# A change to a kernel

A Trainium2 kernel in Tile. Each change is traced through the code before it is run; then its result is given, and at the end why.

## The inputs

From the reference program:

~~~python
kernel_name = 'mk_gnn_resnorm_d1_gnn_r8_b42399'
_drawn_inputs = setup_inputs
def setup_inputs(seed: int=0):
    np.random.seed(seed)
    _w = jnp.asarray
    def _rec_inputs():
        import jax
        import jax.numpy as jnp
        _gk = jax.random.key(seed)
        x = -0.000202 + 1 * jax.random.normal(jax.random.fold_in(_gk, 1), (12500, 128), jnp.float32)
        _s = jax.random.randint(jax.random.fold_in(_gk, 2), (200000,), 0, 12500, jnp.int32)
        _d = jax.random.randint(jax.random.fold_in(_gk, 3), (200000,), 0, 12500, jnp.int32)
        _loop = jnp.arange(12500, dtype=jnp.int32)
        src = jnp.concatenate([_s, _d, _loop])
        dst = jnp.concatenate([_d, _s, _loop])
        _o = jnp.argsort(dst, stable=True)
        src = src[_o]
        dst = dst[_o]
        return (x, src, dst)
    x, src, dst = _rec_inputs()
    def _L0_gnn_setup():
        import jax, jax.numpy as jnp
        import numpy as np
        N_NODES = 6250
        N_EDGES = 100000
        IN_FEAT = 128
        OUT_FEAT = 128
        key = jax.random.key(seed)
        ks = jax.random.split(key, 9)
        s = 1.0 / np.sqrt(IN_FEAT)
        return {'x': jax.random.normal(ks[0], (N_NODES, IN_FEAT), dtype=jnp.float32), 'src': jax.random.randint(ks[1], (N_EDGES,), 0, N_NODES), 'dst': jax.random.randint(ks[2], (N_EDGES,), 0, N_NODES), 'W1': jax.random.uniform(ks[3], (IN_FEAT, OUT_FEAT), jnp.float32, -s, s), 'b1': jax.random.uniform(ks[4], (OUT_FEAT,), jnp.float32, -s, s), 'W2': jax.random.uniform(ks[5], (OUT_FEAT, 1), jnp.float32, -s, s), 'b2': jax.random.uniform(ks[6], (1,), jnp.float32, -s, s), 'W4': jax.random.uniform(ks[7], (IN_FEAT, OUT_FEAT), jnp.float32, -s, s), 'b4': jax.random.uniform(ks[8], (OUT_FEAT,), jnp.float32, -s, s)}
    _L0_gnn_all = _L0_gnn_setup()
    _L0_gnn_in = {k: v for k, v in _L0_gnn_all.items() if k in ('W1', 'b1', 'W2', 'b2', 'W4', 'b4')}
    del _L0_gnn_all
    return {'x': x, 'src': src, 'dst': dst, 'L0_gnn_W1': _L0_gnn_in['W1'], 'L0_gnn_b1': _L0_gnn_in['b1'], 'L0_gnn_W2': _L0_gnn_in['W2'], 'L0_gnn_b2': _L0_gnn_in['b2'], 'L0_gnn_W4': _L0_gnn_in['W4'], 'L0_gnn_b4': _L0_gnn_in['b4']}
def setup_inputs(seed=0):
    import zlib
    import numpy as np
    out = dict(_drawn_inputs(seed))
    spreads = {}
    factors = {'L0_gnn_b1': 26.638}
    for name, (base, spread) in spreads.items():
        noise = np.random.default_rng([zlib.crc32(name.encode()), seed]).standard_normal(out[name].shape)
        drawn = base * np.exp(spread * noise) if base else spread * noise
        out[name] = jnp.asarray(drawn.astype(out[name].dtype))
    for name, factor in factors.items():
        out[name] = (out[name] * factor).astype(out[name].dtype)
    return out
~~~

## The kernel

This version passes the check below. Parts that the changes do not touch are left out, as marked.

~~~python
from contextlib import ExitStack, contextmanager
import concourse.bass as bass
import concourse.tile as tile
from concourse import mybir
from concourse.bass import IndirectOffsetOnAxis, ds
from concourse.masks import make_identity
from concourse._compat import with_exitstack
F32 = mybir.dt.float32
BF16 = mybir.dt.bfloat16
F16 = mybir.dt.float16
I32 = mybir.dt.int32
U16 = mybir.dt.uint16
AF = mybir.ActivationFunctionType
OP = mybir.AluOpType
AX = mybir.AxisListType
SP = mybir.EngineType.SP
IN_ORDER = {mybir.EngineType.PE, mybir.EngineType.DVE, mybir.EngineType.Activation}
P = 128
D = 128
K = 8
J = K // 2
# ... lines 22 to 35 stand in the diff
LB = 5
NH = 4
NX = NH // 2
FIRST = P // K
# ... lines 40 to 50 stand in the diff
LEADS = tuple(range(8))
OPENING = ((0,), (1, 7), (2, 6), (3, 5), (4,))
NU = 4
BP = J * P
RW = BP + HK
# ... lines 56 to 65 stand in the diff
BPL = BL // 2
# ... lines 67 to 75 stand in the diff
@with_exitstack
def gnn_resnorm(
    ctx: ExitStack,
# ... lines 79 to 84 left out
    W2: bass.AP,
# ... lines 86 to 89 left out
):
    nc = tc.nc
    N = x.shape[0]
    E = src.shape[0]
    E1 = PLAIN * BE
    NS = PLAIN - (E1 - E) // CE
    NF = PLAIN + (E - E1) // CE
    TAIL = E - E1 - (NF - PLAIN) * CE
    NK = NS // SUB
# ... lines 99 to 105 stand in the diff
    while n0 < N:
        t = max(1, (N - n0) // P)
        p_ = min(P, (N - n0) // t)
        chunks.append((n0, p_, t))
        n0 += p_ * t
    const = ctx.enter_context(tc.tile_pool(name="const", bufs=1))
    dram = ctx.enter_context(tc.tile_pool(name="dram", bufs=1, space=bass.MemoryType.DRAM))
    z = dram.tile([N, 2 * D], F32, name="z")
    ep = ctx.enter_context(tc.tile_pool(name="edges", bufs=1))
    pp = ctx.enter_context(tc.tile_pool(name="placed", bufs=2))
    sets = [(s0, min(S2, NS - s0), min(S2, NF - s0)) for s0 in range(PLAIN, NS, S2)]
    placed = {0: (const.tile([P, K, PLAIN], I32, name="src0"),
                  const.tile([P, K, PLAIN], BF16, name="rel0"), None)}
# ... lines 119 to 126 left out
    def load(i):
# ... lines 128 to 131 left out
        dp = ep.tile([P, 1], I32, name="dp")
# ... lines 133 to 144 left out
        with nc.allow_non_contiguous_dma(reason="each block's and each part's first dst"):
            for h in range(LISTS):
                at = slice(h * S2, h * S2 + n)
                nc.sync.dma_start(bb[at], bass.AP(
                    tensor=dst.tensor, offset=dst.offset + e0, ap=[[SUB * CE, n // SUB], [0, SUB], [1, 1]]))
                nc.sync.dma_start(dp[at], bass.AP(
                    tensor=dst.tensor, offset=dst.offset + e0, ap=[[CE, n], [1, 1]]))
        return es, ed, bb, dp
# ... lines 153 to 163 stand in the diff
    base_r = early(NS, I32)[0:1, :]
    x2_buf = [early(D) for _ in range(W0)]
    for t in x2_buf:
        nc.vector.memset(t, 0.0)
    def load_bases(c0, c1):
        e0, step = (c0 * BE, BE) if c0 < PLAIN else (E1, CE)
        with nc.allow_non_contiguous_dma(reason="each part's first dst"):
            nc.sync.dma_start(base_r[:, c0:c1], bass.AP(
                tensor=dst.tensor, offset=dst.offset + e0, ap=[[0, 1], [step, c1 - c0]]))
# ... lines 173 to 187 left out
    load_bases(PLAIN, NS)
    wni = const.tile([P, 2, D], F32, name="wni")
    wneg = wni[:, 0, :]
    ident = wni[:, 1, :]
    make_identity(nc, ident)
    rows = {}
    for name, v in (("w2_r", W2), ("b4_r", b4)):
        rows[name] = const.tile([P, D], F32, name=name)
        nc.sync.dma_start(
            rows[name], bass.AP(tensor=v.tensor, offset=v.offset, ap=[[0, P], [1, D]]))
# ... lines 198 to 203 stand in the diff
    ident_b = const.tile([P, P], BF16, name="ident_b")
    iota_row = const.tile([P, P], F32, name="iota_row")
    nc.gpsimd.iota(iota_row, pattern=[[1, P]], base=0, channel_multiplier=0,
                   allow_small_or_imprecise_dtypes=True)
    iota_p = const.tile([P, 1], F32, name="iota_p")
    nc.gpsimd.iota(iota_p, pattern=[[0, 1]], base=0, channel_multiplier=1,
                   allow_small_or_imprecise_dtypes=True)
    lag = const.tile([P, P], F32, name="lag")
# ... lines 212 to 223 left out
    for i, t in enumerate(terms):
        at = slice(i * HALF // 2, i * HALF // 2 + 1)
        nc.vector.tensor_copy(b4_t[at], t[at])
        nc.vector.memset(third[at], 1.0)
    eps_c = const.tile([P, 1], F32, name="eps_c")
    nc.vector.memset(eps_c, EPS)
    ones_r = const.tile([1, P], F32, name="ones_r")
    nc.vector.memset(ones_r, 1.0)
    cps = ctx.enter_context(tc.tile_pool(name="ps_c", bufs=1, space=bass.MemoryType.PSUM))
    fix = cps.tile([P, 512], F32, name="fix")
# ... lines 234 to 239 stand in the diff
    assert BE <= NO * RW
    y2_buf = [const.tile([P, D], F32, name=f"y2{i}") for i in range(2 * NY)]
    for i, t in enumerate(y2_buf):
        nc.vector.memset(t, 0.0)
        for h in range(SUB) if i < NY else (1,):
            nc.sync.dma_start(t[h * HALF + SW:h * HALF + SW + 1, :], b1.rearrange("(o d) -> o d", o=1))
    away = const.tile([P, 1], F32, name="away")
    mine = const.tile([P, 1], F32, name="mine")
    less = const.tile([P, 1], F32, name="less")
    shy = const.tile([P, PLAIN // SUB], F32, name="shy")
# ... lines 250 to 254 left out
    def constants():
# ... lines 256 to 262 left out
        nc.vector.tensor_scalar(mine, half, float(SW), None, op0=OP.is_lt)
# ... lines 264 to 269 left out
        nc.vector.tensor_scalar(node_c, iota_p, float(HT), None, op0=OP.mult)
# ... lines 271 to 276 left out
        nc.vector.tensor_scalar(area_c, iota_row[:, :HR], -float(AREA), float(HR * AREA),
                                op0=OP.mult, op1=OP.add)
        return nodes, (apart, most, area_c)
    wxh_all = const.tile([P, 2 * SUB * HQ, AW], F32, name="wxh")
    wxh_buf = [wxh_all[:, i * SUB * HQ:(i + 1) * SUB * HQ, :] for i in range(2)]
    xT_all = const.tile([P, HX, HK], F32, name="xT")
    xT_flat = xT_all.rearrange("p j e -> p (j e)")
    xT_buf = [xT_flat[:, i * G * P:(i + 1) * G * P].rearrange("p (g e) -> p g e", e=P)
              for i in range(2)]
    wxe_buf = [xT_flat[:, 2 * G * P + i * K * AW:2 * G * P + (i + 1) * K * AW]
               .rearrange("p (k d) -> p k d", d=AW) for i in range(2)]
# ... lines 288 to 294 stand in the diff
    def pairs(s):
        return J if s < NF else JT
    def slots(s):
# ... lines 298 to 314 left out
    def gather(s):
        (src_i, _, _), i = set_of(s)
        for k in slots(s):
# ... lines 318 to 322 left out
            if s < NH and 0 <= at < len(table_steps):
                waits.append((table_steps[at], mybir.DependencyClass.Sync))
            if k == 0 and s in paced:
                waits.append((paced[s], mybir.DependencyClass.Sync))
# ... lines 327 to 330 left out
            gathers.append(ins)
    base_b = const.tile([1, NK], I32, name="base_b")
    base_f = early(NS)[0:1, :]
    first_c = xT_flat[:, late_at:late_at + NS]
    base_c = xT_flat[:, late_at + NS:late_at + 2 * NS].rearrange("p (b h) -> p b h", h=SUB)
    base_cs = base_c.rearrange("p b h -> p (b h)")
# ... lines 337 to 343 stand in the diff
        b0, b1_ = c0 // SUB, c1 // SUB
        nc.vector.tensor_scalar(base_b[:, b0:b1_], base_r[:, c0:c1:SUB], float(N - WB), None,
                                op0=OP.min)
        nc.vector.tensor_scalar(first_b[:, c0:c1], base_r[:, c0:c1], float(N - SW), None,
                                op0=OP.min)
        nc.vector.tensor_copy(base_f[:, c0:c1], base_r[:, c0:c1])
        pb = ps.tile([P, 2 * P * G], F32, name="px")[:, :c1 - c0]
        nc.tensor.matmul(pb, ones_r, base_f[:, c0:c1], start=True, stop=True)
        first = first_c[:, c0:c1]
# ... lines 353 to 383 left out
        pt = ps.tile([P, 2 * P * G], F32, name="px")[:, :n]
# ... lines 385 to 388 left out
    def place_first_dst(s0, m, ps, t):
# ... lines 390 to 397 left out
        nc.scalar.activation(placed[0][1][:, :, s0:s0 + m], r, AF.Copy)
        check(r, WB)
        check(o, SW)
    def place(i, scratch, es, ed, bb, dp):
        s0, n, full = sets[i]
        rows = [slice(0, P)] if full == S2 else [slice(h * S2, h * S2 + full) for h in range(LISTS)]
        lists = [slice(h * S2, h * S2 + n) for h in range(LISTS)]
        apart, most, area_c = hot_c
        v = nc.vector
# ... lines 407 to 413 stand in the diff
        v.tensor_sub(c[:, 2:3], dp, c[:, 2:3])
# ... lines 415 to 421 stand in the diff
                                   op0=OP.add, op1=OP.add)
        yield "s"
        t = ep.tile([P, WL], F32, name="et")
        nc.scalar.activation(t[:, :HL], ed[:, :HL], AF.Identity, scale=float(BIG), bias=c[:, 0:1])
        left = ep.tile([P, WL], F32, name="ew")
        nc.scalar.activation(left[:, :HL], ed[:, :HL], AF.Identity, scale=float(STEP), bias=c[:, 17:18])
        v.memset(left[:, HL:], 0.0)
        loop = float((NOT - 1) * BIG)
        v.tensor_scalar(t[:, HL:], t[:, HL - 1:HL], -loop, None, op0=OP.add)
        v.tensor_scalar(es[:, HL:], ed[:, HL - 1:HL], float(N - 1), None, op0=OP.min)
        C = -(-HL // 2)
# ... lines 433 to 478 left out
        free = ep.tile([P, WL], F32, name="ew")
        hs = free.bitcast(I32)[:, :2 * HKL].rearrange("p (a m) -> p a m", m=HKL)
        low, high = hs[:, 0, :], hs[:, 1, :]
        v.tensor_tensor(
            high.rearrange("p (r e) -> p r e", e=HE), tops,
            area_c.rearrange("p (r o) -> p r o", o=1).to_broadcast([P, HR, HE]), op=OP.subtract)
        hi = free.bitcast(F16)[:, -HKL:]
        hd = ep.tile([P, P * G], F32, name="eq").bitcast(BF16)
        near, far = hd[:, :HK].rearrange("p (l m) -> p l m", l=LISTS), hd[:, HK:HK + HKL]
        v.tensor_scalar(low, high, HOT - 1, None, op0=OP.bitwise_and)
        v.tensor_copy(hi, low)
        v.tensor_scalar(high, high, HOT.bit_length(), (1 << 13) - 1,
                        op0=OP.logical_shift_right, op1=OP.bitwise_and)
# ... lines 492 to 500 stand in the diff
        for q in range(HQ):
            nc.tensor.matmul(pt[:, q, :], hd[:, q * P:(q + 1) * P], ident_b, start=True, stop=True)
        yield "c"
        for q in range(HQ):
            for h in range(LISTS):
                a, e = max(h * HKL - q * P, 0), min((h + 1) * HKL - q * P, P)
                if a < e:
                    nc.scalar.activation(hrel[a:e, :, q], pt[a:e, q, h * S2:(h + 1) * S2], AF.Copy)
        hot_s = dram.tile([HR // RG, S2, LISTS, RG * HE], F16, name=f"hot_s{i}")
        rows_d = dram.tile([S2, RW], BF16, name=f"off_d{i}")
        for h, at in enumerate(lists):
            nc.sync.dma_start(hot_s[:, :n, h, :].rearrange("g p e -> p g e"),
                              hi[at].rearrange("p (g e) -> p g e", e=RG * HE))
            nc.sync.dma_start(
                rows_d[:n, BP:].rearrange("p (l m) -> p l m", l=LISTS)[:, h, :], far[at])
        hots[s0] = hot_s, hrel, n
        yield "s"
# ... lines 518 to 529 stand in the diff
            v.tensor_scalar(mark, mark, -1.0, 1.0, op0=OP.mult, op1=OP.add)
            if j:
                v.tensor_copy(odd[:, :1], c[:, 5:6])
            else:
                v.memset(odd[:, :1], 0.0)
            v.tensor_tensor_scan(odd[:, 1:], mark, keep, c[:, 5:6] if j else 0.0,
                                 op0=OP.mult, op1=OP.add)
            v.tensor_copy(c[:, 5:6], odd[:, m:])
            v.scalar_tensor_tensor(mark, mark, 0.0, odd[:, :m], op0=OP.is_equal, op1=OP.mult,
                                   accum_out=c[:, 6 + j:7 + j])
            v.tensor_add(keep, keep, mark)
            v.scalar_tensor_tensor(w[:, at], t[:, at], float((2 * NOT - 1) * BIG), keep,
                                   op0=OP.min, op1=OP.mult)
            v.tensor_scalar(out_, keep, -1.0, 1.0, op0=OP.mult, op1=OP.add)
            v.tensor_tensor_scan(count, out_, most.to_broadcast([P, m]),
# ... lines 545 to 554 stand in the diff
        v.tensor_add(c[:, 16:17], c[:, 16:17], c[:, 4:5])
        v.tensor_add(c[:, 16:17], c[:, 16:17], c[:, 15:16])
        for r in rows:
            v.tensor_scalar(b[r, 1:2], c[r, 4:5], -1.0, float(WL - BL), op0=OP.mult, op1=OP.add)
# ... lines 559 to 572 stand in the diff
                        op0=OP.logical_shift_right, op1=OP.bitwise_and)
        to = to.rearrange("p (e h) -> p e h", h=2)
        off = ep.tile([P, P * G], F32, name="eq").bitcast(BF16)[:, :BPL]
        nc.scalar.activation(off, to[:, :, 0], AF.Identity, bias=c[:, 1:2])
        for h, at in enumerate(lists):
            nc.sync.dma_start(rows_d[:n, h * BPL:(h + 1) * BPL], off[at])
        yield "k"
        t = ep.tile([P, WL], F32, name="ew")
        nc.scalar.activation(t[:, :BPL], to[:, :, 0], AF.Identity, bias=c[:, 2:3])
        v.tensor_scalar(t[:, BPL:BL], to[:, :, 1], float(NOT), None, op0=OP.is_ge)
# ... lines 583 to 590 left out
        for e, to in ((ends, src_i), (t[:, :BL].rearrange("p (h e) -> p h e", h=2), rel)):
# ... lines 592 to 596 left out
            to = to.rearrange("p (h l k) s -> p h l k s", h=2, l=LISTS)
# ... lines 598 to 603 left out
    with tc.manual_schedule(engines={SP}), tc.tile_pool(name="work", bufs=2) as wp, tc.tile_pool(
        name="ps_y", bufs=2, space=bass.MemoryType.PSUM
    ) as ps_y, tc.tile_pool(
        name="ps_l", bufs=1, space=bass.MemoryType.PSUM
    ) as ps_l:
        parts, blocks = {}, {}
        carry = [None]
        batch = []
        ready = []
        xTs = []
# ... lines 614 to 619 stand in the diff
            turn_y[0] += 1
            if turn_y[0] % 3 == 0:
                return pz.rearrange("p (g d) -> p g d", d=D)
            return ps_y.tile([P, G, D], F32, name="y")
        def wide():
            return ps_l.tile([P, 2 * P * G], F32, name="px")
        def turning():
# ... lines 627 to 633 stand in the diff
                g = at.stop - g0
                for j in range(g0, at.stop):
                    pe = nc.tensor.transpose(px[:, j, :np_], xt[:np_, j, :], ident[:np_, :np_])
                table_steps.append(pe)
                xT = next_xT()
                nc.scalar.activation(xT[:, :g, :np_], px[:, at, :np_], AF.Copy)
                py = y_tile()[:np_, :g]
                for j in range(g):
                    pe = nc.tensor.matmul(py[:, j, :], xT[:, j, :np_], wts[:, 0, :],
# ... lines 643 to 650 left out
        def after(instructions):
            with ExitStack() as stack:
                for i in instructions:
                    stack.enter_context(tc.issue_after(i.ins))
                yield
        def load_block(b):
            base = nc.values_load(base_b[0:1, b:b + 1], engines=[SP], min_val=0, max_val=N - WB,
                                  skip_runtime_bounds_check_because="base_b is at most N - WB")
            xw = wp.tile([P, D], F32, name="xw", bufs=5)
            nc.sync.dma_start(xw[:WB], x[ds(base, WB), :])
# ... lines 661 to 666 stand in the diff
                    first_b[0:1, b * SUB + h:b * SUB + h + 1], engines=[SP], min_val=0, max_val=N - SW,
                    skip_runtime_bounds_check_because="first_b is at most N - SW")
                rows = z[ds(first, SW), :D] if b >= W0 else x[ds(first, SW), :]
                to = y2b if h and b * SUB >= PLAIN else x2
                nc.sync.dma_start(to[h * HALF:h * HALF + SW, :], rows)
            if b * SUB >= PLAIN:
                (_, _, rows_d), i = set_of(b * SUB)
                to_all = wp.tile([P, RW], BF16, name="to_all")
# ... lines 675 to 685 left out
        def window(b):
            d = blocks[b]
            pw = turning()
# ... lines 689 to 694 left out
            pw = turning()
# ... lines 696 to 703 left out
        def load_dst(b):
            for h in range(SUB):
                nc.sync.dma_start(
                    ring(b)[h * HALF:(h + 1) * HALF].bitcast(I32),
                    bass.AP(tensor=dst.tensor, offset=dst.offset + (b * SUB + h) * BE,
                            ap=[[0, HALF], [1, BE]]))
        def plain_one_hots(b):
            oh = ring(b)
            for h in range(SUB):
# ... lines 713 to 732 stand in the diff
            for k0 in range(0, K if s < PLAIN else J, J):
                if s < NH:
                    spread_x(s, k0, copy_x(turn_x(s, k0)))
                    continue
                y = y_tile() if s < PLAIN - 1 else ps_y.tile([P, G, D], F32, name="y")
                d["y"].append(y)
                for j in range(J if s < PLAIN else pairs(s)):
                    nc.tensor.matmul(y[:, j, :], d["oh"][:, (k0 + j) * P:(k0 + j + 1) * P],
                                     y_of(s), start=True, stop=True)
        def turn_x(s, k0):
            px = turning().rearrange("p (k e) -> p k e", e=P)
# ... lines 744 to 746 left out
        def copy_x(px):
            xT = next_xT()
# ... lines 749 to 755 left out
                nc.tensor.matmul(y[:, j, :], d["oh"][:, (k0 + j) * P:(k0 + j + 1) * P],
                                 y_of(s), start=True, stop=False)
# ... lines 758 to 768 left out
        def logits(s):
            zs = rows_of(s)
            lg = parts[s]["lg"] = wp.tile([P, K, 1], F32, name="lg")
# ... lines 772 to 804 left out
        def gate_sums(s):
            wx = wx_of(s)
# ... lines 807 to 811 left out
        def weigh(s):
            zs = rows_of(s)
            if s < PLAIN:
                wx = wx_of(s)
# ... lines 816 to 820 left out
            wx = wx_of(s)[:, :, :D]
            if s < NF:
                xs = zs[:, :KV, D:]
                w, wx = w[:, :KV], wx[:, :KV]
            else:
                xs, w, wx = filled(zs[:, :, D:], s), filled(w, s), filled(wx, s)
            nc.vector.tensor_tensor(wx, xs, w.to_broadcast(list(xs.shape)), op=OP.mult)
        def weigh_rest(s):
            if s < NF:
                wx = wx_of(s)
                for k in range(KV, K):
                    nc.scalar.activation(wx[:, k, :D], rows_of(s)[:, k, D:], AF.Copy,
                                         scale=wx[:, k, D:D + 1])
# ... lines 834 to 836 left out
        newest = [None]
# ... lines 838 to 856 left out
        def hot_tiles(f, x=0):
# ... lines 858 to 860 left out
            for t in range(HT):
                nc.scalar.activation(of[:, t, :], hot_src[:, i % NU, :w], AF.Abs,
                                     bias=nodes[:, t:t + 1])
            nc.scalar.activation(of, of, AF.Relu, scale=-1.0, bias=1.0)
        def hot_products(f, x=0, pd=None):
# ... lines 866 to 872 left out
            to = pd.rearrange("p (m r e) -> p r m e", r=RG, e=HE)
# ... lines 874 to 878 left out
        def hot_out(f, pd):
            i0, g, i1, i = f
            pd = pd.rearrange("p (m l e) -> p m l e", l=LISTS, e=RG * HE)
            to = xT_all.rearrange("p j (l m) -> p j l m", l=LISTS)
            x = g * RG * HE
            a = i0
            while a < i1:
                j = (a - PLAIN) % HX
                m = min(i1 - a, HX - j)
                nc.scalar.activation(to[:, j:j + m, :, x:x + RG * HE], pd[:, a - i0:a - i0 + m], AF.Copy)
                a += m
        def tables():
            for r in range(0, HR, RG):
# ... lines 892 to 931 stand in the diff
            nc.vector.tensor_tensor(
                d["owh"], iota_f.to_broadcast([P, n, WB]),
                hrel[:, j:j + SUB, :].rearrange("p j (q o) -> p (j q) o", o=1).to_broadcast([P, n, WB]),
                op=OP.is_equal)
        def shift(b):
            sh = blocks[b]["sh"] = wp.tile([P, WB], F32, name="sh")
# ... lines 938 to 958 left out
        def add_up(s, halves=(0, 1)):
# ... lines 960 to 964 left out
            wx = wx_of(s)
# ... lines 966 to 971 left out
        def terms_of(s):
            wx = wx_of(s).rearrange("p (h k) d -> p k h d", h=2)
# ... lines 974 to 1007 left out
        def root():
            for sd, mv, of in rooted:
                m = len(of)
                nc.vector.reciprocal(sd[:WB, :m], sd[:WB, :m])
                ready.extend((base, vb[:WB], mv[:WB, j, 0:1], sd[:WB, j:j + 1])
                             for j, (base, vb) in enumerate(of))
            rooted.clear()
        def normalize(b):
            root()
            d = blocks.pop(b)
            mine = d["own"]
            nc.vector.tensor_sub(mine, mine, d["a"][:WB, :D])
            if not batch:
                batch.append((wp.tile([P, LB, 2], F32, name="mv"), []))
            mv, of = batch[0]
            i = len(of)
            v = wp.tile([P, D], F32, name="v", bufs=LB + 1)
            nc.vector.scalar_tensor_tensor(
                v[:WB], d["u"], d["deg"], mine, op0=OP.mult, op1=OP.add)
            st = wp.tile([P, nc.vector.BN_STATS_DIM], F32, name="st")
            nc.vector.bn_stats(st[:WB], v[:WB])
            nc.vector.bn_aggr(mv[:WB, i, :], st[:WB])
            of.append((d["base"], v))
            left = NK - 1 - b
            if len(of) == LB or left < 3:
                m = len(of)
                sd = wp.tile([P, LB], F32, name="sd")
                nc.scalar.activation(sd[:WB, :m], mv[:WB, :m, 1], AF.Sqrt, bias=eps_c[:WB])
                rooted.append((sd, mv, of))
                batch.clear()
            if left < 3:
                root()
            for _ in range(min(1 if left >= 12 else 3, len(ready))):
                base, vb, mean, rstd = ready.pop(0)
                o = wp.tile([P, D], F32, name="o", bufs=2)
                nc.vector.tensor_scalar(o[:WB], vb, mean, rstd, op0=OP.subtract, op1=OP.mult)
                nc.sync.dma_start(out[ds(base, WB), :], o[:WB])
            assert left or not ready
        def fetch(b):
            if b < NK:
# ... lines 1048 to 1070 left out
        where = [lambda: ps_l.tile([P, P * G], F32, name="pa")]
        steps = [place(0, lambda: where[0](), *loaded), "k"]
        def advance(kinds, n=1):
            for _ in range(n):
                if steps[0] is None or steps[1] not in kinds:
                    return
                steps[1] = next(steps[0], None)
                if steps[1] is None:
                    steps[0] = None
# ... lines 1080 to 1082 left out
        rest_of = fetches[len(LEADS):]
        tiled = []
        def tiles_of(group):
            x = 0
            for f in group:
                hot_tiles(f, x)
                tiled.append((f, x))
                x += (f[2] - f[0]) * EP
        def products_of_tiles():
            bank = None
            for f, x in tiled:
                bank, pd = hot_products(f, x, bank)
                opened.append((f, pd))
# ... lines 1096 to 1102 stand in the diff
        def spend(kinds, most=NS):
            while most and credit[0] > 0 and steps[0] is not None and steps[1] in kinds:
                credit[0] -= cost[steps[1]]
                advance(kinds)
                most -= 1
        def early_part(s):
            b, h = divmod(s, SUB)
            if s == 8:
                tables()
            credit[0] = min(credit[0] + 5.5, 5.5) if s < PLAIN - 5 else 200.0
            if s == PLAIN - 4:
                credit[0] = 200.0
# ... lines 1115 to 1121 stand in the diff
                    fetch(b + 2)
                if NY <= b + 1 < W0:
                    window(b + 1)
            elif b and b + 3 < PLAIN // SUB:
# ... lines 1126 to 1131 stand in the diff
            spend("c")
            logits(s)
            ends.append(newest[0])
# ... lines 1135 to 1138 left out
            if s + 1 < NH:
                parts[s + 1]["y"] = []
                spread_x(s + 1, 0, copied.pop())
                xT = copy_x(turn_x(s + 1, J))
# ... lines 1143 to 1145 left out
                if s + 2 < NH:
                    px = turn_x(s + 2, 0)
# ... lines 1148 to 1151 left out
            if tiled:
                products_of_tiles()
            advance("p")
            gate_sums(s)
# ... lines 1156 to 1163 stand in the diff
                normalize(b - 2)
            spend("ksmz")
            if h == 0 and b + 1 < PLAIN // SUB:
                plain_one_hots(b + 1)
# ... lines 1168 to 1175 stand in the diff
            groups.append(fetches[i:i + len(group)])
            for f in groups[-1]:
                last = next((j for j, of in enumerate(groups) if any(e[3] == f[3] - NU for e in of)), -1)
                firsts.setdefault(PLAIN - 9 + last + 1, []).append(f)
# ... lines 1180 to 1199 left out
        where[0] = wide
        with after(done[9]):
            for b in range(NY):
# ... lines 1203 to 1206 left out
        with tc.manual_schedule(engines=IN_ORDER):
            for s in range(PLAIN):
                early_part(s)
# ... lines 1210 to 1215 stand in the diff
                if PLAIN + AHEAD <= s + 3 < NS:
                    paced[s + 3] = newest[0]
# ... lines 1218 to 1224 stand in the diff
                i, loaded = edges.pop(s)
# ... lines 1226 to 1284 stand in the diff
                part(s)
    bad_i = const.tile([P, 1], I32, name="bad_i")
    with tc.tile_pool(name="post_ps", bufs=1, space=bass.MemoryType.PSUM) as pps:
        one = const.tile([P, 1], F32, name="one")
        nc.vector.tensor_reduce(one, bad, AX.X, OP.max)
        pb = pps.tile([P, P], F32, name="pb2")
        nc.tensor.transpose(pb, one.to_broadcast([P, P]), ident)
# ... lines 1292 to 1296 left out
def any_dst(tc, x, out, src, dst, wneg, wts, b1, W2, b2_c, b4, b4_r, ident, iota_row, iota_p, eps_c):
    nc = tc.nc
    N = x.shape[0]
    E = src.shape[0]
    NT = -(-N // P)
    NF = N // P
    NR = (NT + 1) * P
# ... lines 1304 to 1306 left out
    with tc.tile_pool(name="g_dram", bufs=1, space=bass.MemoryType.DRAM) as dram:
        z = dram.tile([NR, 2 * D], F32, name="z")
        acc = dram.tile([NR, AW], F32, name="acc")
        with tc.tile_pool(name="g_pre", bufs=1) as ep:
            ZW = 3 * AW
# ... lines 1312 to 1314 left out
            for c in range(0, NR // P * AW, ZW):
                c1 = min(c + ZW, NR // P * AW)
# ... lines 1317 to 1320 left out
        with tc.tile_pool(name="g_tab", bufs=2) as tp, tc.tile_pool(
            name="g_tab_ps", bufs=2, space=bass.MemoryType.PSUM
        ) as tps:
            for t0, nt, n in groups:
# ... lines 1325 to 1331 left out
                for j in range(nt):
                    px = tps.tile([P, P], F32, name="gpx")
                    nc.tensor.transpose(px[:, :n], xs[:n, j, :], ident[:n, :n])
                    xT = tp.tile([P, P], F32, name="gxT")
# ... lines 1336 to 1340 left out
        with tc.tile_pool(name="gen1", bufs=1) as g1, tc.tile_pool(
            name="gen", bufs=2
        ) as gp, tc.tile_pool(name="gen_ps", bufs=2, space=bass.MemoryType.PSUM) as gps:
# ... lines 1344 to 1348 left out
            w2_r = g1.tile([P, D], F32, name="w2_r")
# ... lines 1350 to 1352 left out
            def block(e0, n_k, n_p):
# ... lines 1354 to 1362 left out
                for k, n in enumerate([n_p] * n_k):
# ... lines 1364 to 1373 left out
                    lg = gp.tile([P, 1], F32, name="glg")
# ... lines 1375 to 1393 left out
                    nc.vector.scalar_tensor_tensor(
                        e[:n, :n], same[:n, :n], 1.0, lower[:n, :n], op0=OP.mult, op1=OP.mult,
                        accum_out=c[:n, 0:1])
# ... lines 1397 to 1399 left out
                    to = gp.tile([P, 1], I32, name="gto")
# ... lines 1401 to 1411 left out
        with tc.tile_pool(name="g_fin", bufs=2) as fp, tc.tile_pool(
            name="g_fin_ps", bufs=2, space=bass.MemoryType.PSUM
        ) as fps:
            for t0, nt, n in groups:
                for j in range(nt):
# ... lines 1417 to 1421 left out
                    px = fps.tile([P, P], F32, name="fpx")
                    nc.tensor.transpose(px[:, :n], xs[:n], ident[:n, :n])
                    xT = fp.tile([P, P], F32, name="fxT")
# ... lines 1425 to 1438 left out
                    mv = fp.tile([P, 2], F32, name="fmv")
                    nc.vector.bn_aggr(mv[:n], st[:n])
                    sd = fp.tile([P, 1], F32, name="fsd")
# ... lines 1442 to 1448 left out
def kernel(**inputs):
# ... lines 1450 to 1454 left out
    for name in _INS:
        a = _np.ascontiguousarray(inputs[name])
        arrays[f"in_{name}_dram"] = a
        args.append(nc.dram_tensor(f"in_{name}_dram", a.shape, mybir.dt.from_np(a.dtype), kind="ExternalInput").ap())
    shape = tuple(inputs['x'].shape)
    args.append(nc.dram_tensor("out_0_dram", shape, F32, kind="ExternalOutput").ap())
# ... lines 1461 to 1464 left out
~~~

## The check

Each version is built for the chip and then run in the instruction-level simulator with its race detector on. The run must end, and the outputs must be finite and agree with the reference within bounds. A version can fail by a data race, a semaphore race, a deadlock, NaN or inf, wrong values, a read of memory that it has not written, or a refusal by the build. The simulator fills memory that was never written with NaN and refuses most reads of bytes that still belong to an earlier tile. Tile gives a tile its slot at its first write; tiles of one tag take their slots in the order in which the code first writes them, while other ready work may be reordered; a deadlock over slots is found when the kernel is built.

## Change 1, to the kernel above

~~~diff
--- before.py
+++ after.py
@@ -22,14 +22,15 @@
 KV = 4
 BE = K * P
 SUB = 2
-WB = 96
-SW = 48
+WB = 104
+SW = 56
+LW = 32
 HALF = 64
 AW = 130
 G = 4
 TC = 8
 TG = 7
-NZ = 7
+NZ = 6
 NW = 4
 EW = NW - 1
 AHEAD = 4
@@ -40,11 +41,11 @@
 MORE = 2
 PLAIN = FIRST + MORE
 HS = 16
-HR = 24
+HR = 32
 HT = 2
 HB = 8
-HX = HB + SUB
-RG = 3
+HX = HB + 1
+RG = 4
 HK = HR * HS
 HQ = HK // P
 HOT = P * HT
@@ -56,10 +57,9 @@
 NO = 2
 NY = 3
 W0 = 3
-LAST = 121
 LISTS = 2
 S2 = P // LISTS
-CE = 1402
+CE = 1532
 HL = CE // LISTS
 WL = HL + 1
 BL = BE // LISTS
@@ -67,9 +67,10 @@
 HE = HS // LISTS
 HKL = HR * HE
 PM = 53
-BIG = 1 << 16
+BIG = 1 << 14
 STEP = (PM + 1) * HOT
-AREA = SW * STEP
+AREA = LW * STEP
+MOVES = 9
 TAKEN = -float(1 << 26)
 NOT = P
 EPS = 1e-5
@@ -99,7 +100,8 @@
     JT = -(-TAIL // (2 * P))
     assert HOT == 256 and PM == 53 and (HR + 1) * AREA < 1 << 24 and CE % LISTS == 0
     assert N < BIG and HR * HOT <= N and len(LEADS) == HR // RG
-    assert HK % P == 0 and HX % SUB == 0 and PLAIN % SUB == 0 and SW < HALF and SUB * HALF == P
+    assert HK % P == 0 and PLAIN % SUB == 0 and SW < HALF and SUB * HALF == P
+    assert HK == P * G and 2 * AW + D + WB <= 512 and LW <= SW
     assert NS == NF + 1 and NS % SUB == 0 and TAIL <= BL and SUB == 2
     chunks = [(n0, P, TC) for n0 in range(0, N - P * TC + 1, P * TC)]
     n0 = len(chunks) * P * TC
@@ -153,11 +155,12 @@
     of_buf = const.tile([P, max(HT * RG * HB * HS, BE)], F32, name="of")
     tabs = const.tile([P, HR, HT, D], F32, name="tabs")
     tabs_flat = tabs.rearrange("p r t d -> p (r t d)")
+    spare_z = tabs_flat[:, HR * HT * D - 2 * K * D:].rearrange("p (k d) -> p k d", d=2 * D)
     used_of = [0]
     def early(n, dtype=F32):
         a = used_of[0]
         used_of[0] = a + -(-n // (2 if dtype == BF16 else 1))
-        assert used_of[0] <= HR * HT * D
+        assert used_of[0] <= HR * HT * D - 2 * K * D
         t = tabs_flat[:, a:used_of[0]]
         return t if dtype == F32 else t.bitcast(dtype)
     src_f = load_first(src, 0, FIRST)
@@ -198,6 +201,8 @@
     b4_r, w2_r = rows["b4_r"], rows["w2_r"]
     b2_c = const.tile([P, 1], F32, name="b2_c")
     nc.sync.dma_start(b2_c, bass.AP(tensor=b2.tensor, offset=b2.offset, ap=[[0, P], [1, 1]]))
+    w2_c = const.tile([P, 1], F32, name="w2_c")
+    nc.sync.dma_start(w2_c, W2)
     nc.sync.dma_start(wts[:, 1, :], W4)
     src_g = load_first(src, FIRST, MORE)
     dst_g = load_first(dst, FIRST, MORE)
@@ -234,6 +239,7 @@
     iota_f = fix[:, :WB].rearrange("p (o m) -> p o m", o=1)
     own_f = fix[:, WB:WB + D]
     w2_b = fix[:, WB + D:WB + 2 * D]
+    lgh = fix[:, 512 - 2 * K - SUB * HQ:512 - 2 * K].rearrange("p (i q) -> p i q", q=HQ)
     gate = fix[:, 512 - 2 * K:].rearrange("p (i k) -> p i k", k=K)
     w2_f = w2_r.rearrange("p (o m) -> p o m", o=1)
     oh_all = const.tile([P, NO * RW], F32, name="oh")
@@ -288,7 +294,7 @@
     for t in wxe_buf:
         nc.vector.memset(t[:, :, D + 1:], 1.0)
     late_at = 2 * G * P + 2 * K * AW
-    assert late_at + 2 * NS <= HX * HK
+    assert late_at + 2 * NS <= HX * HK and WB + 2 * D + 2 * K + SUB * HQ <= 512
     hot_src = const.tile([P, NU, RG * HB * HS], F16, name="hot_src")
     hots = {}
     zbuf = [const.tile([P, K, 2 * D], F32, name=f"zbuf{i}") for i in range(NZ)]
@@ -337,7 +343,7 @@
     first_b = const.tile([1, NS], I32, name="first_b")
     step_c = const.tile([P, NK], F32, name="step_c")
     nc.vector.memset(step_c[:, 0:1], 0.0)
-    NB = 12
+    NB = 13
     bad = const.tile([P, 12 + NB * len(sets)], F32, name="bad")
     nc.vector.memset(bad, 0.0)
     def bases(c0, c1, ps):
@@ -407,7 +413,7 @@
         c = ep.tile([P, 24], F32, name="col")
         d0, nxt = ed[:, 0:1], ed[:, HL:]
         v.tensor_scalar(c[:, 0:1], dp, -float(BIG), float(NOT * BIG), op0=OP.mult, op1=OP.add)
-        v.tensor_scalar(c[:, 17:18], dp, -float(STEP), float(HR * AREA), op0=OP.mult, op1=OP.add)
+        v.tensor_scalar(c[:, 17:18], d0, -float(STEP), float(HR * AREA), op0=OP.mult, op1=OP.add)
         v.tensor_scalar(c[:, 1:2], dp, -float(N - SW), 0.0, op0=OP.add, op1=OP.max)
         v.tensor_scalar(c[:, 1:2], c[:, 1:2], -float(NOT), None, op0=OP.add)
         v.tensor_scalar(c[:, 2:3], bb, float(N - WB), float(NOT), op0=OP.min, op1=OP.add)
@@ -415,7 +421,11 @@
         v.tensor_sub(c[:, 3:4], nxt, d0)
         v.tensor_sub(c[:, 18:19], nxt, dp)
         b = bad[:, 12 + NB * i:12 + NB * (i + 1)]
+        v.tensor_sub(c[:, 19:20], d0, dp)
+        for k in range(2):
+            v.tensor_add(c[:, 20 + k:21 + k], c[:, 1 + k:2 + k], c[:, 19:20])
         v.tensor_scalar(b[:, 0:1], c[:, 18:19], -float(SW - 1), None, op0=OP.add)
+        v.tensor_scalar(b[:, 12:13], c[:, 3:4], -float(LW - 1), None, op0=OP.add)
         v.tensor_scalar(b[:, 2:3], c[:, 2:3], -1.0, -float(NOT), op0=OP.mult, op1=OP.add)
         for r in rows:
             v.scalar_tensor_tensor(b[r, 3:4], c[r, 2:3], float(NOT - WB + 1), c[r, 18:19],
@@ -492,9 +502,9 @@
         v.tensor_scalar(high, high, float(-(-(1 << 16) // ((PM + 1) // 2))), None, op0=OP.mult)
         v.tensor_scalar(high, high, 16, None, op0=OP.logical_shift_right)
         v.tensor_scalar(low, high, float(SW), 0.0, op0=OP.is_ge, op1=OP.add, accum_out=c[:, 15:16])
-        v.tensor_scalar(far, high, c[:, 1:2], float(NOT), op0=OP.add, op1=OP.add)
+        v.tensor_scalar(far, high, c[:, 20:21], float(NOT), op0=OP.add, op1=OP.add)
         for h in range(LISTS):
-            v.tensor_scalar(near[:, h, :], high, c[:, 2:3], float(NOT), op0=OP.add, op1=OP.add)
+            v.tensor_scalar(near[:, h, :], high, c[:, 21:22], float(NOT), op0=OP.add, op1=OP.add)
         yield "p"
         hrel = pp.tile([P, S2, HQ], BF16, name="hrel")
         pt = scratch()[:, :HQ * P].rearrange("p (q j) -> p q j", q=HQ)
@@ -518,12 +528,12 @@
         w = ep.tile([P, WL], I32, name="ed")
         NC = 4
         C = -(-WL // NC)
-        assert 3 * C <= WL - HKL // 2 and 3 * C < 2 * P * G
+        assert 3 * C <= WL - HKL // 2 and 2 * HKL <= WL - HKL // 2 and 2 * C < 2 * P * G
         for j in range(NC):
             at = slice(j * C, min(j * C + C, WL))
             m = at.stop - at.start
             pw = scratch()[:, :2 * P * G]
-            odd, count, far_on = pw[:, :m + 1], pw[:, C + 1:C + 1 + m], pw[:, 2 * C + 1:2 * C + 1 + m]
+            odd, count = pw[:, :m + 1], pw[:, C + 1:C + 1 + m]
             keep, out_, mark = (free[:, k * C:k * C + m] for k in range(3))
             v.tensor_scalar(keep, t[:, at], float(NOT * BIG), None, op0=OP.is_ge)
             v.scalar_tensor_tensor(mark, t[:, at], float(BIG), keep, op0=OP.is_ge, op1=OP.add)
@@ -545,10 +555,8 @@
                                  c[:, 4:5] if j else 0.0, op0=OP.add, op1=OP.min)
             v.tensor_copy(c[:, 4:5], count[:, m - 1:])
             move = out_.bitcast(I32)
-            v.tensor_mul(far_on, count, keep)
-            v.tensor_scalar(keep, far_on, float(LAST), None, op0=OP.is_ge)
-            v.scalar_tensor_tensor(move, keep, -float(P + LAST), far_on, op0=OP.mult, op1=OP.add)
-            v.scalar_tensor_tensor(w[:, at], move, 24, w[:, at], op0=OP.logical_shift_left,
+            v.tensor_mul(move, count, keep)
+            v.scalar_tensor_tensor(w[:, at], move, 31 - MOVES, w[:, at], op0=OP.logical_shift_left,
                                    op1=OP.bitwise_or)
             yield "s" if j < NC - 1 else "m"
         v.tensor_reduce(c[:, 16:17], c[:, 6:6 + NC], AX.X, OP.add)
@@ -559,14 +567,14 @@
             v.tensor_sub(b[r, 10:11], c[r, 16:17], c[r, 3:4])
             v.tensor_scalar(b[r, 10:11], b[r, 10:11], -float(HKL + 1), None, op0=OP.add)
             v.tensor_scalar(b[r, 11:12], b[r, 10:11], -1.0, None, op0=OP.mult)
-        assert SW + HKL < 2 * LAST and LAST < P - 1 and WL <= 2 * P * G
-        for r, m in enumerate([1 << r for r in range(7)] + [LAST]):
-            u = ep.tile([P, WL], I32, name="et" if r % 2 else "ew")
+        assert SW + HKL < 1 << MOVES and BIG << 8 == 1 << (31 - MOVES) and MOVES % 2 and WL <= 2 * P * G
+        for r, m in enumerate([1 << r for r in range(MOVES)]):
+            u = ep.tile([P, WL], I32, name="ew" if r % 2 else "et")
             bit = scratch().bitcast(I32)[:, :WL]
-            v.tensor_scalar(bit, w, 7 - r, 31, op0=OP.logical_shift_left, op1=OP.arith_shift_right)
+            v.tensor_scalar(bit, w, MOVES - r, 31, op0=OP.logical_shift_left, op1=OP.arith_shift_right)
             v.scalar_tensor_tensor(u, bit, -1, w, op0=OP.bitwise_xor, op1=OP.bitwise_and)
             v.copy_predicated(u[:, :WL - m].bitcast(F32), bit[:, m:], w[:, m:].bitcast(F32))
-            yield "m" if r < 7 else "z"
+            yield "m" if r < MOVES - 1 else "z"
             w = u
         to = ep.tile([P, WL], I32, name="ed")[:, :BL]
         v.tensor_scalar(to, w[:, :BL], BIG.bit_length() - 1, 2 * NOT - 1,
@@ -614,6 +622,7 @@
         def next_xT():
             xTs.append(xT_buf[len(xTs) % len(xT_buf)])
             return xTs[-1]
+        staged = [*zbuf[NX:], spare_z]
         pz = ps_l.tile([P, P * G], F32, name="pz")
         turn_y = [0]
         def y_tile():
@@ -627,7 +636,7 @@
             return ps_l.tile([P, P * G], F32, name="pd")
         def table_chunk(c, xt):
             n0, np_, m = chunks[c]
-            zt = zbuf[NX + c % (NZ - NX)]
+            zt = staged[c % len(staged)]
             px = wide().rearrange("p (t e) -> p t e", e=P)
             for g0 in range(0, m, G):
                 at = slice(g0, min(g0 + G, m))
@@ -661,6 +670,8 @@
             blocks[b] = {"base": base, "xw": xw}
             y2 = blocks[b]["y2"] = y2_buf[b % NY]
             y2b = blocks[b]["y2b"] = y2_buf[NY + b % NY] if b * SUB >= PLAIN else y2
+            if PLAIN <= b * SUB < PLAIN + NY * SUB:
+                nc.vector.memset(y2[HALF:], 0.0)
             x2 = blocks[b]["x2"] = y2 if b >= W0 else x2_buf[b]
             for h in range(SUB):
                 first = nc.values_load(
@@ -713,20 +724,21 @@
                 parts[b * SUB + h] = {"oh": oh[h * HALF:(h + 1) * HALF]}
             nc.scalar.activation(oh, oh.bitcast(I32), AF.Abs, scale=mine, bias=shy[:, b:b + 1])
             nc.scalar.activation(oh, oh, AF.Relu, scale=-1.0, bias=1.0)
-        def one_hot(s):
-            b, h = divmod(s, SUB)
-            if h:
-                return
+        def one_hot(b, c0=0, c1=RW):
             at = (b - PLAIN // SUB) % NO * RW
             oh = oh_all[:, at:at + RW]
             blocks[b]["oh"] = oh
-            for i in range(SUB):
-                parts[s + i] = {"oh": oh[i * HALF:(i + 1) * HALF]}
-            nc.scalar.activation(oh, blocks[b]["to_all"], AF.Abs, scale=mine, bias=away)
+            if not c0:
+                for i in range(SUB):
+                    parts[b * SUB + i] = {"oh": oh}
+            oh = oh[:, c0:c1]
+            nc.scalar.activation(oh, blocks[b]["to_all"][:, c0:c1], AF.Abs, scale=mine, bias=away)
             nc.scalar.activation(oh, oh, AF.Relu, scale=-1.0, bias=1.0)
         def y_of(s):
             b, h = divmod(s, SUB)
-            return blocks[b]["y2b" if h else "y2"][h * HALF:(h + 1) * HALF, :]
+            if s >= PLAIN:
+                return blocks[b]["y2b" if h else "y2"]
+            return blocks[b]["y2"][h * HALF:(h + 1) * HALF, :]
         def spread_y(s):
             d = parts[s]
             d["y"] = []
@@ -892,40 +904,33 @@
                 nc.sync.dma_start(
                     tabs[:, r:r + RG], x[r * HOT:(r + RG) * HOT, :].rearrange(
                         "(r p t) d -> p r t d", p=P, t=HT))
-        def hot_px(b, q):
-            n = 2 * P * G // (2 * D)
-            t = (blocks[b]["px"] if q < n else pz).rearrange("p (q i d) -> p q i d", i=2, d=D)
-            return t[:, q % n]
-        def hot_rows(b):
-            s = b * SUB
-            blocks[b]["px"] = wide()
-            j = (s - PLAIN) % HX
-            xT = xT_all[:, j:j + SUB, :]
-            for h in range(SUB):
-                for q in range(HQ):
-                    to = hot_px(b, h * HQ + q)
-                    at = slice(q * P, (q + 1) * P)
-                    nc.tensor.matmul(to, xT[:, h, at], wni, start=True, stop=False)
-                    oh, y = parts[s + h]["oh"], y_of(s + h)
-                    if h:
-                        oh, y = blocks[b]["oh"], blocks[b]["y2b"]
-                    newest[0] = nc.tensor.matmul(to[:, 0, :], oh[:, BP + q * P:BP + (q + 1) * P], y,
-                                                 start=False, stop=True)
-        def hot_logits(b):
+        def hot_turned(t):
+            xT = xT_all[:, (t - PLAIN) % HX, :]
+            nc.tensor.matmul(pz, wneg, xT, start=True, stop=False)
+            nc.tensor.matmul(pz, y_of(t), blocks[t // SUB]["oh"][:, BP:], start=False, stop=True)
+        def hot_relu(t):
+            hr = parts[t]["hr"] = wp.tile([P, HK], F32, name="hr", bufs=1)
+            nc.scalar.activation(hr, pz, AF.Relu)
+        def hot_rows(t):
+            xT = xT_all[:, (t - PLAIN) % HX, :]
+            hr = parts[t]["hr"]
+            for q in range(HQ):
+                at = slice(q * P, (q + 1) * P)
+                nc.tensor.matmul(lgh[:, t % SUB, q:q + 1], hr[:, at], w2_c, start=True, stop=True)
+            for q in range(HQ):
+                at = slice(q * P, (q + 1) * P)
+                newest[0] = nc.tensor.transpose(pz[:, at], xT[:, at], ident)
+        def hot_weights(t):
+            b, h = divmod(t, SUB)
+            wx = wxh_buf[b % len(wxh_buf)][:, h * HQ:(h + 1) * HQ, :]
+            nc.scalar.activation(wx[:, :, D:D + 1], lgh[:, h].rearrange("p (q e) -> p q e", e=1),
+                                 AF.Sigmoid, bias=b2_c)
+            for q in range(HQ):
+                nc.scalar.activation(wx[:, q, :D], pz[:, q * P:(q + 1) * P], AF.Copy,
+                                     scale=wx[:, q, D:D + 1])
+        def one_hot_h(b):
             d = blocks[b]
-            lg = wp.tile([P, SUB * HQ, 1], F32, name="lgh")
-            for q in range(SUB * HQ):
-                h = wp.tile([P, D], F32, name="hh", bufs=1)
-                nc.vector.scalar_tensor_tensor(
-                    h, hot_px(b, q)[:, 0, :], 0.0, w2_r, op0=OP.max, op1=OP.mult,
-                    accum_out=lg[:, q, :])
-            wx = d["wxh"] = wxh_buf[b % len(wxh_buf)]
-            nc.scalar.activation(wx[:, :, D:D + 1], lg, AF.Sigmoid, bias=b2_c)
-        def hot_weights(b):
-            d = blocks[b]
-            wx = d["wxh"]
-            for q in range(SUB * HQ):
-                nc.scalar.activation(wx[:, q, :D], hot_px(b, q)[:, 1, :], AF.Copy, scale=wx[:, q, D:D + 1])
+            d["wxh"] = wxh_buf[b % len(wxh_buf)]
             (_, hrel, _), j = hot_set(b * SUB)
             n = SUB * HQ
             d["owh"] = wp.tile([P, n, WB], F32, name="owh")
@@ -1096,7 +1101,7 @@
             tiled.clear()
         def fetch_step(s):
             for f in rest_of:
-                if f[0] - 5 == s:
+                if f[0] - 4 == s:
                     tiles_of([f])
         credit = [0.0]
         cost = {"k": 0.85, "s": 3.5, "p": 3.5, "m": 2.5, "z": 0.0, "c": 0.0, None: 0.0}
@@ -1115,7 +1120,7 @@
                 spend("kspmcz")
                 assert steps[0] is None
                 credit[0] = 0.0
-            for f in firsts.get(s, []) + [f for f in rest_of if max(f[0] - 8, PLAIN - 5) == s]:
+            for f in firsts.get(s, []) + [f for f in rest_of if max(f[0] - 7, PLAIN - 4) == s]:
                 hot_load(f)
             if h == 0:
                 if b + 2 >= NY:
@@ -1126,6 +1131,9 @@
                 load_dst(b + 3)
             while opened:
                 hot_out(*opened.pop(0))
+            if s == PLAIN - 1:
+                hot_turned(PLAIN)
+                hot_relu(PLAIN)
             if h and b:
                 total(b - 1)
                 own(b - 1)
@@ -1156,8 +1164,10 @@
             weigh(s)
             if s + 2 < NH:
                 copied.append(copy_x(px))
-            if s + 2 >= PLAIN:
-                one_hot(PLAIN + 2 * h)
+            if s == PLAIN - 2:
+                one_hot(PLAIN // SUB)
+            if s == PLAIN - 1:
+                one_hot(PLAIN // SUB + 1, 0, BP)
             if h:
                 shift(b)
             if h == 0 and b > 1:
@@ -1168,8 +1178,9 @@
             if s - (PLAIN - 9) in range(len(OPENING)):
                 tiles_of(groups[s - (PLAIN - 9)])
             fetch_step(s)
-            if s == PLAIN - 2:
-                hot_rows(PLAIN // SUB)
+            if s == PLAIN - 1:
+                hot_rows(PLAIN)
+                hot_weights(PLAIN)
         ends = []
         groups, firsts, i = [], {}, 0
         for at, group in enumerate(OPENING, PLAIN - 9):
@@ -1210,6 +1221,8 @@
         for t in (wx_buf[EW], *wxh_buf):
             nc.vector.memset(t[:, :, D + 1:], 1.0)
         add_up(PLAIN - 1)
+        px = wide()
+        where[0] = lambda: px
         def spread_ahead(s):
             if s + 2 < NS:
                 spread_y(s + 2)
@@ -1218,7 +1231,8 @@
                     gather(s + 3)
         def part(s):
             b, h = divmod(s, SUB)
-            credit[0] = min(credit[0] + 2.1, 5.0)
+            t = s + 1
+            credit[0] = min(credit[0] + 2.5, 5.0)
             if s in turns:
                 edges[s + 3] = turns[s], load(turns[s])
             if s in edges:
@@ -1226,59 +1240,57 @@
                 assert steps[0] is None
                 steps[:] = place(i, lambda: where[0](), *loaded), "k"
             for f in rest_of:
-                if f[0] - 8 == s:
+                if f[0] - 7 == s:
                     hot_load(f)
             if h == 0:
                 fetch(b + 2)
             if s == PLAIN:
                 normalize(b - 2)
             done_b = h == 1 and PLAIN // SUB - 1 <= b - 1 < NK
+            if t < NS:
+                hot_turned(t)
             while opened:
                 hot_out(*opened.pop(0))
-            if h == 1:
-                advance("c")
+            if t < NS:
+                hot_relu(t)
             if done_b:
                 total(b - 1)
+            advance("c")
             if s < NS:
                 logits(s)
             if done_b:
                 finish(b - 1)
             spread_ahead(s)
+            if tiled:
+                products_of_tiles()
+            if t < NS:
+                hot_rows(t)
             if h == 0 and PLAIN // SUB <= b - 1 < NK:
                 add_block(b - 1)
-            if tiled:
-                products_of_tiles()
-            if h == 1 and b + 1 < NK:
-                hot_rows(b + 1)
             if h == 1 and b < NK:
                 begin_block(b)
+            if h == 0 and b + 1 < NK:
+                one_hot(b + 1, BP, RW)
+            if h == 1 and b + 2 < NK:
+                one_hot(b + 2, 0, BP)
+            if t < NS:
+                hot_weights(t)
             if s < NS:
                 open_gate(s)
-            if s < NS:
                 if h == 0:
-                    hot_logits(b)
+                    one_hot_h(b)
                 else:
                     shift(b)
+                    spend("kz", 1)
                 weigh(s)
-            if h == 1:
-                spend("kz", 1)
-            if h == 0 and b < NK:
-                hot_weights(b)
-            if s < NS:
                 gate_sums(s)
             if done_b:
                 own(b - 1)
             if s < NS:
                 weigh_rest(s)
-            if h == 1:
-                spend("kz")
-            elif b < NK:
-                where[0] = lambda: blocks[b]["px"]
-                spend("kspmz")
+            spend("kspmz")
             if done_b:
                 normalize(b - 1)
-            if h and s + 3 < NS:
-                one_hot(s + 3)
             fetch_step(s)
         with tc.manual_schedule(engines=IN_ORDER):
             for s in range(PLAIN, NS + 4):
~~~

### Trace

1. Hunks in order.
- Constants: WB 96→104, SW 48→56, new LW=32, NZ 7→6, HR 24→32, HX 10→9, RG 3→4, so HK=512, HQ=4, HKL=256, RW=1024; CE 1402→1532, BIG 2^14, AREA=LW*STEP, MOVES=9, LAST removed.
- Asserts rewritten.
- `spare_z`: last 2048 columns of `tabs`; `early` capped below it.
- `w2_c` [P,1] loaded from W2; `lgh` carved from PSUM tile `fix`.
- NB 13, new check column `b[:, 12:13]`; `c` columns 17, 19, 20, 21 in `place`.
- Move field at bit 22, nine shift rounds, tags "et"/"ew" swapped.
- `staged` adds `spare_z` to the table staging.
- `memset(y2[HALF:], 0.0)` for the first late blocks; `one_hot` by column range; `y_of` returns 128 partitions for late parts.
- `hot_turned/relu/rows/weights` per part through `pz`, `hr`, `lgh`.
- Schedule offsets; one `px = wide()` kept as scratch for `place`; `part` reordered.

2. Counts. PLAIN=18, E=412500, E1=18432. (E1-E)//CE = -258, so NS=276; NF=18+257=275; TAIL=394068-393724=344 ≤ BL=512. NS is even, NK=138, JT=2. AREA=32*13824=442368; 33*AREA=14.6M < 2^24. N=12500 < 16384; HR*HOT=8192 ≤ N; HR//RG=8=len(LEADS). 2*AW+D+WB=492 ≤ 512. late_at=1024+2080=3104, plus 552 is 3656 ≤ 9*512=4608. `fix`: 104+256+16+8=384; `lgh` takes columns 488..495, `gate` 496..511, disjoint. WL=767, C=192, 576 and 512 ≤ 639; SW+HKL=312 < 512; BIG<<8 = 2^22. BE ≤ NO*RW. All printed asserts hold.

3. SBUF. Growth per partition: `tabs` +8 KiB (24→32 KiB), `xT_all` 15360→18432 B, `oh_all` +1 KiB, `wxh` +2080 B, `hot_src` +1 KiB, `of_buf` 4096 B unchanged at max(1024,1024), `owh` 2×(3328-2304), `hr` +2 KiB, `to_all` +512 B, edge tiles about 260 B each. That is about 21 KiB against 8 KiB freed by NZ and 0.5 KiB by `hh`. The old total needs left-out allocations, so the margin under 208 KiB cannot be formed; it remains an open risk. PSUM: fix 1 bank, ps_y 2, pz 1, px 2, pd 1, pa 1: no new tag.

4. Does the windows' geometry fit the data? Mean degree is 33. A part of 1532 edges spans about 46 nodes, deviation near 1.3, against SW-1=55. A list of 766 spans about 23 against LW-1=31. A block of 3064 spans about 93, deviation near 1.8, against WB-1=103. All margins exceed five deviations; the `bad` columns, now 13 per set with index 12 written by the new `tensor_scalar`, route a miss to `any_dst`.

5. List-relative keys. `left` now counts from `d0`, so the decoded `high` is relative to the list's first dst. `c[:,19]=d0-dp` is added into columns 20, 21, which `far` and `near` read: this restores part and block offsets. Columns 19..21 lie inside `c`'s 24 and are written before use. The `is_ge SW` test on `high` still separates invalid entries only by the left-out encoding; `high` is a 13-bit value times 2428 shifted by 16, formula unchanged.

6. Move loop. `w` holds t below 255*2^14+2^14=2^22; move occupies bits 22..30. Round r shifts left by 9-r, bringing bit 22+r to bit 31: r=0 gives 22, r=8 gives 30. Shifts 1..256 cover 511 ≥ 312; slice WL-256=511 is valid. `tensor_mul(move, count, keep)` reads one PSUM input and writes int32 SBUF. Tags: r=0 now takes "et", releasing `t`, whose last read is the NC loop; r=1 takes "ew", after `free`; r=8 ends in "et". The later `t = ep.tile(name="ew")` follows r=7, whose last reader is round 8. No slot is awaited by its own reader.

7. `spare_z`. It covers tabs rows 24..31. `table_chunk` stages there; `tables()` overwrites at s==8. Both are accesses to one tile, so Tile orders the DMA write after the staging reads. `staged` has 4+1=5 entries, as before. The chunk loop's position is left out; `table_steps` gating parts below NH=4 places it before s==8.

8. `pz` shared by `y_tile` and the hot chain. In `part(s)`: `hot_turned` (PE), `hot_relu` (ACT reads), `logits`, `spread_ahead`, `hot_rows` transposes, `hot_weights`. Does `spread_y` take `pz` in between? `y = y_tile() if s < PLAIN - 1 else ps_y.tile(...)` closes it for parts 17 onward. In `early_part(17)`, `hot_turned(18)` precedes `logits(17)`, but part 17's y is in ps_y by the same line; part 16's was consumed in `early_part(16)`. Other callers such as `window` use `turning()`, tag "pd".

9. Accumulation. `matmul(pz, wneg, xT, start=True)` writes 512 fp32 columns, exactly one bank; the second adds `y.T @ oh[:, 512:]`. They are adjacent on TensorE, and the Trainium skill, TensorE page, states matmuls start and end in program order. Both use K=128, one row tile. The `lgh` matmuls start in `fix`'s bank; the Trainium skill, PSUM page, states a first matmul clears bits and not data, so `iota_f`, `own_f`, `gate` survive, and each `lgh` column is a complete group. Cross-engine same-bank pairs inside `fix` are serialized by Tile's bank tracking. A left-out open group on `gate` spanning `hot_rows` is not shown.

10. Full-height y. For h=0, y2 rows 64.. must be zero: the memset runs for b=9,10,11, buffers 0,1,2, before late loads; afterwards h=1 rows go to `y2b`. It removes the b1 row at 120 from y2, needed only in `y2b`, which keeps it. The y2 buffer of b=9 (fetched at s=14) belonged to block 6, last read when part 13 was spread. `y2b` rows 0..63 stay at their first memset. Row 56 and 120 fit since SW<HALF.

11. One-hot timing, NO=2. Block 9 full at s=16 (slot 0); block 10 columns 0..511 at s=17 (slot 1); its hot columns at s=18, read by `hot_turned(20)` at s=19. At s=19 `one_hot(11,0,BP)` overwrites slot 0 pair columns; spreads of parts 18, 19 are done. `hot_turned(19)` at s=18 read slot 0 hot columns before s=20 rewrites them. `spread_y(22)` at s=20 finds `parts[22]`. `to_all` bufs 2: block 11 fetched at s=18 follows block 9, last read at s=16; block 12 at s=20 follows block 10, read at s=18. Last: t=275 at s=274, block 137 hot columns written at s=272.

12. `xT_all` ring, HX=9. A fetch starting at part i0 loads at i0-7 (at `PLAIN - 4` if that is later), tiles at i0-4, products at i0-3, `hot_out` at i0-2. It writes parts i0..i0+7, overwriting slots of i0-9..i0-2. Part i0-2 was last read at s=i0-3; part i0-1, in use at s=i0-2, keeps the ninth slot. First read of i0 is at s=i0-1. Staggering of the fetch groups is left out. The opening still writes HB parts over the early aliases at unchanged steps.

13. `wxh_buf`: `hot_weights(t)` for block b+1, h=0, runs at s=2b+1, overwriting block b-1's buffer, read by `add_block(b-1)` at s=2b. The memset of column D+1 after `hot_weights(PLAIN)` touches a disjoint column. `hr` bufs 1 is read within the step; the long-lived `px` has no later printed `wide()` caller in `part`.

14. Weighing. No printed line yields a certain fault. Open risks rank: SBUF space at build, then a slot cycle on "px" from a left-out caller, then wrong values in the key encoding. The riskiest new access is `pz` between `hot_turned` and `hot_weights`, closed by the `s < PLAIN - 1` condition in `spread_y`. The forecast is a pass.

Verdict before the run: it passes the check (chance of passing: 62 in 100).

### Result

The version deadlocked.

~~~text
DeadlockException: Deadlock detected!
Tile mv_31472 (needed by I-31477, InstBNStatsAggregate from kernel.py::1034) is waiting for a slot of tag 'mv' (without tag= or offset=, a tile's tag is its name) of pool 'work' (bufs=2); all of that tag's slots are held by mv_30384, mv_31377.
If the tiles on a line above must be live at the same time, raise bufs= for their tag or give some of them another tag.
  line 1473, in kernel: with tile.TileContext(nc) as tc:
~~~

## Trying a fix

The message: a `bn_aggr` in `normalize` needs a third `mv`, while `mv_30384` and `mv_31377` hold both slots of pool `work`. With `CE` 1532, NS is 276 and NK 138. Blocks 130 to 134 fill one batch at `LB` = 5. Block 135 has `left` = 2, so it closes a batch of one. Its `ready` list then has six entries, and `3` pops leave 133, 134 and 135, which hold both tiles. Block 136 writes a new `mv` before its own pops, and DVE is kept in order, so the releasing reads can never come first. With NK = 150, blocks 145 to 147 closed together and the list was drained. `sd`, also two slots, has the same cycle. A repair through the drain limit must read all five older entries at block 135; popping up to `LB` frees both tags without memory.

~~~diff
--- before.py
+++ after.py
@@ -1043,5 +1043,5 @@
             if left < 3:
                 root()
-            for _ in range(min(1 if left >= 12 else 3, len(ready))):
+            for _ in range(min(1 if left >= 12 else LB, len(ready))):
                 base, vb, mean, rstd = ready.pop(0)
                 o = wp.tile([P, D], F32, name="o", bufs=2)
~~~

At block 135 five of six entries are read, which frees the `mv` and `sd` of blocks 130 to 134 for block 136. Block 136 then reads 135 and 136, and block 137 reads itself, so the last assert holds. The two `o` slots are reused in pop order, and `v` lives shorter. The deadlock lay close to the end of the kernel, so few slot cycles can remain; the key encoding and the new check column are still untested. Chance of passing: 70 in 100.

The patched version passed the check.

The run confirms that draining up to `LB` entries clears the deadlock and that the outputs hold; the patched version was not run on a chip. It cures the fault and keeps every part of the change. It gives up the spread of the last outputs: blocks 130 and 135 each drain five entries in a row through two `o` slots, so later ones wait for earlier stores. Reading all five older entries at block 135 is what this limit has to reach, but it is not the only possible repair: a third slot for both `mv` and `sd`, along the lines of the message's advice, is another. That `sd` alone would deadlock was not run.

## Why change 1 failed

Tiles of one tag that are live together need that many slots, and a tile's last readers must not stand behind the write that waits for its slot. The message's advice gives the first half, `tc.manual_schedule(engines=IN_ORDER)` the second. With NK = 150 the entries of blocks 140 to 144 had all been read by block 146, so the early flush at block 147 left only its own three entries, and the limit of 3 drained them before block 148. No line of `normalize` secured that; the old count did.

On a chip. The build stops while the instructions are being ordered, so no program exists and nothing reaches a chip.

The trace in hindsight. No step visited `normalize`. Step 2 computed "NS is even, NK=138, JT=2", and the trace then used NK only for the last one-hot trip in step 11. It took unchanged code to be unaffected by the new count. The printed lines `left = NK - 1 - b`, `if len(of) == LB or left < 3` and `min(1 if left >= 12 else 3, len(ready))` had to be run by hand for the last blocks.

Step 6's "No slot is awaited by its own reader" looked only at the tags "et" and "ew". Step 14's "No printed line yields a certain fault" does not stand.

The three open risks of step 14 were SBUF space, a slot cycle on "px" and the key encoding. None of them stops the patched version, which differs from the failing one only in the drain limit.

To carry over. When a constant changes a trip count, rerun by hand the last trips of unchanged code that batches by a fixed size and flushes early near the end. Count the live tiles of each tag against `bufs`, in the engine's fixed order.
